# A change to a kernel

A Trainium2 kernel in raw Bass. Each change is traced through the code before it is run; then its result is given, and at the end why.

## The inputs

From the reference program:

~~~python
kernel_name = 'mk_gnn_resnorm_d2_gnn_r32_81ebd7'
~~~

The reference program's inputs, by name, type and shape:

~~~text
x: float32 [3125, 256]
src: int32 [53125]
dst: int32 [53125]
edge_attr_64: float32 [53125, 64]
edge_weight: float32 [53125]
L0_gnn_W1: float32 [256, 256]
L0_gnn_b1: float32 [256]
L0_gnn_W2: float32 [256, 256]
L0_gnn_b2: float32 [256]
L1_gnn_eps: float32 []
L1_gnn_ee_w1: float32 [64, 256]
L1_gnn_ee_b1: float32 [256]
L1_gnn_ee_w2: float32 [256, 256]
L1_gnn_ee_b2: float32 [256]
L1_gnn_w1: float32 [256, 1024]
L1_gnn_b1: float32 [1024]
L1_gnn_g1: float32 [1024]
L1_gnn_be1: float32 [1024]
L1_gnn_w2: float32 [1024, 1024]
L1_gnn_b2: float32 [1024]
L1_gnn_g2: float32 [1024]
L1_gnn_be2: float32 [1024]
L1_gnn_w3: float32 [1024, 256]
L1_gnn_b3: float32 [256]
L1_gnn_bn_g: float32 [256]
L1_gnn_bn_b: float32 [256]
~~~

## The kernel

This version passes the check below. Parts that the changes do not touch are left out, as marked.

~~~python
from contextlib import ExitStack
import concourse.bass as bass
from concourse import mybir
F32 = mybir.dt.float32
F32R = mybir.dt.float32r
I32 = mybir.dt.int32
ALU = mybir.AluOpType
ACT = mybir.ActivationFunctionType
AX_X = mybir.AxisListType.X
N, E, D, ED, H = 3125, 53125, 256, 64, 1024
P = 128
BLOCKS = -(-N // P)
TILES = E // N
LAST_ROWS = N - (BLOCKS - 1) * P
LAST_TILES = -(-E // P) - (BLOCKS - 1) * TILES
ROWS_PADDED = BLOCKS * P
EDGES_PADDED = BLOCKS * TILES * P
EDGES = [1, 4]
PAIRS = [(0, 2), (2, 2), (4, 2), (6, 2), (8, 2), (10, 2), (12, 2), (14, 2), (16, 1)]
NP = len(PAIRS)
# ... lines 21 to 26 stand in the diff
KH = H // 128
ROWS, LOW = 33, 32
LN_EPS = 1e-5
NORM_EPS = 1e-12
SLOPE = 0.2
SUMS = 10
def wait(eng, sem, value):
    if isinstance(value, int) and value <= 0:
        return
    eng.wait_ge(sem, value)
class Near:
    skewed = True
    def __init__(self, edge):
        self.edge = edge
        self.steps = [(-1, TILES - edge, edge), (0, 0, 4)] + [(0, j, m) for j, m in PAIRS[2:]] + [(1, 0, edge)]
# ... lines 42 to 47 stand in the diff
        if k < 2:
            return SUMS * (q - 1) + 2
        if PAIRS[k][0] + PAIRS[k][1] <= TILES - self.edge:
            return SUMS * (q - 1) + k + 1
        return SUMS * q + 1
OH_SLOTS = TILES + 2 * EDGES[-1]
OH_GROUPS = [(0, 0), (1, 1), (2, 3), (4, 5), (6, 8), (9, 9)]
class General:
    skewed = False
    @staticmethod
    def slot_free(q, k):
        return NP * q + k + 1
# ... lines 60 to 67 left out
def equal(dve, out_, lanes, which, m):
    for i in range(m):
        ins = dve.tensor_scalar(out_[:, i, :], lanes, which[:, i:i + 1], None, ALU.is_equal)
    return ins
def is_last(b):
    return isinstance(b, int) and b == BLOCKS - 1
def has_pair(b, k):
    return exists(b) and (k < LAST_PAIRS or not is_last(b))
def near_sum_steps(b):
    first = 1 if isinstance(b, int) and b == 0 else 0
    last = LAST_PAIRS if is_last(b) else SUMS
    return [c for c in range(first, last)]
def exists(b):
    return not isinstance(b, int) or 0 <= b < BLOCKS
def near_inc(b, c):
# ... lines 83 to 88 stand in the diff
                ee_w2, ee_b2, m_w1, m_b1, m_g1, m_be1, m_w2, m_b2, m_g2, m_be2, m_w3, m_b3, bn_g, bn_b,
                ident_in, out):
    x1_dram = nc.dram_tensor("x1_dram", (ROWS_PADDED, D), F32).ap()
    hbase_dram = nc.dram_tensor("hbase_dram", (ROWS_PADDED, D), F32).ap()
    table_dram = nc.dram_tensor("table_dram", (ROWS_PADDED, 2 * D), F32).ap()
    with ExitStack() as keep:
# ... lines 95 to 100 left out
        dst_f = sb("dst_f", [P, BLOCKS, TILES], F32)
        rel = sb("rel", [P, BLOCKS, TILES], F32)
        lane = sb("lane", [P, 3 * P], F32)
        level = sb("level", [1, 1], I32)
        src_all = sb("src_all", [P, BLOCKS * TILES], I32)
# ... lines 106 to 109 left out
        with ExitStack() as ca:
            def sa(name, shape, dt):
                return sb(name, shape, dt, ca)
            def ma(name):
                return sem(name)
            oh = sb("oh", [P, OH_SLOTS, P], F32R)
# ... lines 116 to 169 left out
            ps_w = psum("ps_w", [P, 512], ca)
            consts = ma("consts")
            edges_in = ma("edges_in")
            src_in, weight_in, we1_in = ma("src_in"), ma("weight_in"), ma("we1_in")
# ... lines 174 to 179 stand in the diff
            bad_ready, bad_total, level_ready = ma("bad_ready"), ma("bad_total"), ma("level_ready")
            rel_ready = ma("rel_ready")
            bias0_ready = ma("bias0_ready")
            edge_net = ma("edge_net")
            high = ma("high")
            message = ma("message")
            oh_ready = ma("oh_ready")
            summed = ma("summed")
            s_ready = ma("s_ready")
            s_turned = ma("s_turned")
            sT_ready = ma("sT_ready")
            dense = ma("dense")
            edge_dense = ma("edge_dense")
            dd = ma("dd")
            da = ma("da")
            dd_end = [ma(f"dd_end{n}") for n in range(ENDING)]
            da_end = [ma(f"da_end{n}") for n in range(ENDING)]
            x1_stored, hb_stored = ma("x1_stored"), ma("hb_stored")
            table_stored = ma("table_stored")
# ... lines 199 to 208 left out
            def after(eng, counter, b, n):
                made, at = counter(b)
                if exists(b):
                    wait(eng, made, at + n)
            def edge_bank(b):
                return ps_e[b - (BLOCKS - 3)] if isinstance(b, int) and b >= BLOCKS - 2 else ps_w
            def tile_cols(n, j, m=1):
                return bass.ds(n * TILES + j, m)
# ... lines 217 to 222 left out
        with ExitStack() as cb:
# ... lines 224 to 227 left out
            def place(address):
# ... lines 229 to 249 left out
            grow = s2("grow", [P, TILES, 2 * D], F32R)
# ... lines 251 to 279 left out
            got = [m2(f"got{j}") for j in range(TILES)]
            hb_in, x1_in = m2("hb_in"), m2("x1_in")
            oh2_ready = m2("oh2_ready")
            sum_done = m2("sum_done")
            h_ready = m2("h_ready")
# ... lines 285 to 294 left out
            fin = m2("fin")
# ... lines 296 to 300 left out
            FIN = 12
            X1_READ = 8
# ... lines 303 to 308 left out
        def _(sp):
            def load_attr(n, c):
                j, m = CHUNKS[c]
                sp.nop(nofuse=True)
                sp.dma_start(attr[0:ED, j * P:(j + m) * P],
                             attrT[:, bass.ds((n * TILES + j) * P, m * P)]).then_inc(attr_in[c], 16)
            sp.dma_start(dst_i[:, :, :].rearrange("p b j -> p (b j)"), dst).then_inc(edges_in, 16)
            sp.dma_start(src_all[:, :], src).then_inc(src_in, 16)
# ... lines 317 to 338 left out
            def load_near_attr(q, c):
                wait(sp, edge_net, NP * (q - 1) + 3 * c + 3)
                load_attr(q, c)
            def load_xs(b):
                wait(sp, s_ready, b)
                sp.nop(nofuse=True)
                sp.dma_start(xs[:, :], rows(x, b)).then_inc(xs_in, 16)
            def load_xT(b):
                wait(sp, dense, b)
                sp.nop(nofuse=True)
                sp.dma_start(xTb[:, :, :], xT[:, :, bass.ds(b * P, P)]).then_inc(xT_in, 16)
# ... lines 350 to 353 left out
            def store_table(b, par):
                wait(sp, table_stored, 16 * b)
                sp.nop(nofuse=True)
                wait(sp, x1_stored, 16 * b)
                sp.nop(nofuse=True)
                after(sp, dd_of, b, TABLE_MADE)
                sp.nop(nofuse=True)
                sp.dma_start(rows(table_dram, b), table[par][:, :, :].rearrange("p a d -> p (a d)").bitcast(F32))\
                  .then_inc(table_stored, 16)
                sp.dma_start(rows(x1_dram, b), x1[par][:, :]).then_inc(x1_stored, 16)
            def store_hb(b, par):
                wait(sp, hb_stored, 16 * b)
                sp.nop(nofuse=True)
                after(sp, dd_of, b, HB_MADE)
                sp.nop(nofuse=True)
                sp.dma_start(rows(hbase_dram, b), hb[par][:, :]).then_inc(hb_stored, 16)
            def store(b, par):
                store_table(b, par)
                store_hb(b, par)
            for c in range(1, 3):
                load_attr(0, c)
# ... lines 375 to 390 stand in the diff
                    else:
                        sp.dma_start(rows(out, b), res[:, :]).then_inc(out_stored, 16)
                def enter():
                    for source, at, width in ((m_b1, 0, H), (m_b2, H, H), (m_b3, 2 * H, D)):
                        sp.dma_start(bias[:, at:at + width], source).then_inc(bias_in, 16)
                    for tile, source in ((g1, m_g1), (be1, m_be1), (g2, m_g2), (be2, m_be2), (bng, bn_g), (bnb, bn_b)):
                        sp.dma_start(tile[:, :], source).then_inc(consts2, 16)
                    sp.wait_ge(x1_stored, 16 * BLOCKS)
# ... lines 399 to 409 stand in the diff
                        iteration(i)
                    with sp.Fori(3, BLOCKS - 1) as i:
                        iteration(i)
                    for i in range(BLOCKS - 1, BLOCKS + 2):
                        iteration(i)
# ... lines 415 to 423 stand in the diff
                    general_block(BLOCKS - 1)
                return near, general
            second_near, second_general = second_stage()
            with sp.If(lvl > 0):
# ... lines 428 to 433 left out
                for b in range(1, BLOCKS - 1):
# ... lines 435 to 438 left out
                    if not is_last(b + 1):
                        load_near_attr(b + 1, 2)
                    load_xT(b)
                    if exists(b - 2):
                        store(b - 2, b % 2)
# ... lines 444 to 457 left out
            with sp.Else():
# ... lines 459 to 466 left out
                def general_block(b):
# ... lines 468 to 470 left out
                    with sp.Fori(0, BLOCKS) as n:
                        for c in range(3):
                            sp.wait_ge(message, NP * (b * BLOCKS + n) + 3 * c + 3)
# ... lines 474 to 481 left out
        def _(pool):
            pool.iota(lane[:, :], [[1, 3 * P]], base=-P, channel_multiplier=0,
                      allow_small_or_imprecise_dtypes=True).then_inc(pool_ready, 1)
            pool.iota(base[:, :], [[P, BLOCKS], [0, TILES]], base=0, channel_multiplier=0,
# ... lines 486 to 490 left out
            def stage_idx(n, c):
                j0, m = CHUNKS[c]
                pool.tensor_copy(idx[c][:, :], src_all[:, tile_cols(n, j0, m)]).then_inc(idx_ready[c], 1)
            def gather_chunk(q, c, start=0):
                j0, m = CHUNKS[c]
                pool.wait_ge(idx_ready[c], q + 1 + (1 if start else 0))
                pool.nop(nofuse=True)
                for j in range(j0, j0 + m):
                    if j % 2 == 0:
                        wait(pool, message, start + NP * (q - 1) + j // 2 + 1)
                        pool.nop(nofuse=True)
# ... lines 502 to 507 stand in the diff
            for c in range(3):
                gather_chunk(0, c)
            pool.wait_ge(level_ready, 1)
            lvl = pool.value_load(level[0:1, 0:1])
            def near_gathers(q):
                for j in range(LAST_TILES if is_last(q) else TILES):
                    if j % 2 == 0:
                        pool.wait_ge(message, NP * (q - 1) + j // 2 + 1)
                        pool.nop(nofuse=True)
                    pool.indirect_dma_start(
# ... lines 518 to 523 stand in the diff
                    near_gathers(q)
                second_near(path)
            def general_program():
                for j in range(TILES):
                    pool.wait_ge(gathered[j], 16)
                def general_block(b):
                    with pool.Fori(0, BLOCKS) as n:
                        q = b * BLOCKS + n
                        for c in range(3):
                            pool.wait_ge(message, NP * q + 3 * c + 3)
                            stage_idx(n, c)
                            gather_chunk(q, c, NP)
# ... lines 536 to 539 left out
            def second_stage():
                def stage_idx(n, c):
                    j0, m = CHUNKS[c]
                    pool.tensor_copy(idx2[c][:, :], src_all[:, tile_cols(n, j0, m)]).then_inc(idx2_ready[c], 1)
                def gather_chunk(path, q, c):
                    j0, m = CHUNKS[c]
                    pool.wait_ge(idx2_ready[c], q + 1)
                    pool.nop(nofuse=True)
                    for j in range(j0, j0 + m):
                        if j % 2 == 0:
                            wait(pool, sum_done, path.slot_free(q, j // 2))
                            pool.nop(nofuse=True)
                        pool.indirect_dma_start(
# ... lines 553 to 573 stand in the diff
                    def general_block(b):
                        with pool.Fori(0, BLOCKS) as n:
                            q = b * BLOCKS + n
                            for c in range(3):
                                pool.wait_ge(sum_done, General.slot_free(q, (CHUNKS[c][0] + CHUNKS[c][1] - 1) // 2))
# ... lines 579 to 587 left out
        def _(pe):
# ... lines 589 to 595 left out
            def edge_layer(q, k, start=0):
                j0, m = PAIRS[k]
                pe.wait_ge(attr_in[k // 3], 16 * (q + 1 + (1 if start else 0)))
                wait(pe, message, start + NP * q + k - 2)
                for j in range(j0, j0 + m):
                    mm = pe.matmul(ps_e[k % 3][:, (j - j0) * D:(j - j0 + 1) * D],
                                   attr[:, j * P:(j + 1) * P], we1[:, :], start=True, stop=True)
                mm.then_inc(edge_net, 1)
            def add_tile(bank, j, slot, start, stop):
                pe.matmul(ps_sum[bank][:, :], oh[:, slot, :], msg[:, j, 0, :], start=start, stop=False,
                          skip_group_check=True)
                return pe.matmul(ps_sum[bank][:, :], oh[:, slot, :], msg[:, j, 1, :], start=False, stop=stop,
                                 skip_group_check=True)
            def near_step(path, b, c, bank):
                _, j0, m = path.steps[c]
                first, last = near_sum_steps(b)[0], near_sum_steps(b)[-1]
                if c == first:
                    wait(pe, s_ready, b - 1)
                pe.wait_ge(oh_ready, SUMS * b + c + 1)
                if 2 <= c <= NP - 1:
                    pe.wait_ge(message, NP * b + c + 1)
                elif c == 1 and first == 1:
                    pe.wait_ge(message, 2)
                elif c == SUMS - 1:
                    pe.wait_ge(message, NP * (b + 1) + (path.edge + 1) // 2)
                for j in range(j0, j0 + m):
                    mm = add_tile(bank, j, path.slot[c] + j - j0, c == first and j == j0,
                                  c == last and j == j0 + m - 1)
                mm.then_inc(summed, near_inc(b, c))
            def turn(b):
                pe.wait_ge(s_ready, b + 1)
                wait(pe, sT_ready, b)
                for n in range(4):
                    mm = pe.transpose(ps_t[:, n * P:(n + 1) * P], s_r[:, n * 128:(n + 1) * 128], ident[:, :])
                mm.then_inc(s_turned, 1)
            def products(b, part):
                k = part % KD
                if part < KD:
                    if isinstance(b, int) and b == 0 and k == 0:
# ... lines 635 to 641 left out
                elif part < 2 * KD:
                    if k == 0:
                        pe.wait_ge(sT_ready, b + 1)
                    mm = pe.matmul(ps_d[:, 0:D], sT[:, k * P:(k + 1) * P], w2T_sb[:, k, :], start=False,
                                   stop=(k == KD - 1))
                    if k == KD - 1:
                        mm.then_inc(dense, 1)
                else:
                    if k == 0 and edge_bank(b) is ps_w:
                        after(pe, dd_of, b - 1, HB_MADE)
                    elif k == 0:
                        pe.wait_ge(message, NP * (BLOCKS - 1) + b - (BLOCKS - 3) + 1)
                    mm = pe.matmul(edge_bank(b)[:, 0:D], sT[:, (KD + k) * P:(KD + k + 1) * P], we2[:, k, :],
                                   start=(k == 0), stop=(k == KD - 1))
                    if k == KD - 1:
                        mm.then_inc(edge_dense, 1)
# ... lines 658 to 673 left out
            def near_program(path):
# ... lines 675 to 681 left out
                before, last = BLOCKS - 2, BLOCKS - 1
# ... lines 683 to 703 left out
            def general_program():
                pe.wait_ge(consts, N_CONST)
                pe.wait_ge(prep, 3)
                pe.matmul(ps_sum[0][:, 0:D], zero_oh[:, :], eb1[:, :], start=True, stop=True,
                          skip_group_check=True).then_inc(summed, NP)
                def general_block(b):
                    wait(pe, s_ready, b)
# ... lines 711 to 714 left out
                    with pe.Fori(0, BLOCKS) as n:
                        q = b * BLOCKS + n
                        for k, (j0, m) in enumerate(PAIRS):
                            edge_layer(q, k, NP)
                            pe.wait_ge(oh_ready, NP * q + k + 1)
                            pe.wait_ge(message, NP * (q + 1) + k + 1)
                            for j in range(j0, j0 + m):
                                mm = add_tile(0, j, j, False, False)
                            mm.then_inc(summed, 1)
# ... lines 724 to 729 left out
            def second_stage():
                def enter(made):
                    pe.wait_ge(*made)
                    pe.wait_ge(prep2, 2)
                    for bank in [ps_z[layer][:, n, :] for layer in range(2) for n in range(2)] + [ps_y[:, :]]:
                        for half in range(2):
                            mm = pe.matmul(bank[:, half * D:(half + 1) * D], zero2[:, :], zrow[:, :], start=half == 0,
                                           stop=half == 1, skip_group_check=True)
                    mm.then_inc(banks_written, 1)
                def add_tile(j, slot, start, stop):
                    pe.matmul(ps_s[:, 0:D], oh[:, slot, :], grow[:, j, 0:D], start=start, stop=False,
# ... lines 741 to 757 stand in the diff
                    for k in range(KD):
                        mm = pe.transpose(ps_tr[:, 0, k * P:(k + 1) * P], h[:, k * 128:(k + 1) * 128], ident[:, :])
                    mm.then_inc(h_turned, 1)
                def three(acc, left, right, stop):
                    for a, b in ((0, 0), (0, 1), (1, 0)):
                        mm = pe.matmul(acc, left[a], right[b], start=False, stop=stop and a == 1,
                                       skip_group_check=True)
                    return mm
                def layer1(b, n):
# ... lines 767 to 770 left out
                    for k in range(KD):
                        mm = three(ps_z[0][:, n, :], [hT[:, a, k * P:(k + 1) * P] for a in range(2)],
                                   [w[:, k, cols] for w in (w1_high, w1_low)], k == KD - 1)
                    mm.then_inc(z_done[0], 1)
                def layer2(b, n):
                    pe.wait_ge(z_open[1][n], b + 1)
                    cols = slice(n * 512, (n + 1) * 512)
                    for k in range(KH):
                        if n == 0 and k % 4 == 0:
                            pe.wait_ge(a_ready[0], 2 * b + k // 4 + 1)
                        mm = three(ps_z[1][:, n, :], [a1[:, a, k, :] for a in range(2)],
                                   [w[:, k, cols] for w in (w2_high, w2_low)], k == KH - 1)
                    mm.then_inc(z_done[1], 1)
                def layer3(b, half):
                    if half == 0:
                        pe.wait_ge(y_open, b + 1)
                    pe.wait_ge(a_ready[1], 2 * b + half + 1)
                    for k in range(half * KH // 2, (half + 1) * KH // 2):
                        mm = three(ps_y[:, 0:D], [a2[:, a, k, :] for a in range(2)],
                                   [w[:, k, :] for w in (w3_high, w3_low)], k == KH - 1)
                    if half == 1:
                        mm.then_inc(y_done, 1)
                def turn_z(path, layer, b, half):
                    if layer == 0:
                        pe.wait_ge(hT_ready, b + 1)
                        wait(pe, relu_out[1], 2 * (b - 1) + half + 1)
                    else:
                        pe.wait_ge(relu_out[0], 2 * b + half + 1)
                        if path.skewed and exists(b + 1):
                            pe.wait_ge(hT_ready, b + 2)
                    pe.wait_ge(zn_ready[layer][half], b + 1)
                    for c in range(4):
                        k = 4 * half + c
                        mm = pe.transpose(ps_tr[:, half, c * P:(c + 1) * P], zn[:, k * 128:(k + 1) * 128],
                                          ident[:, :])
                    mm.then_inc(turned2[layer], 1)
# ... lines 807 to 813 stand in the diff
                        turn_h(path, i)
                    if exists(i - 1):
                        layer2(i - 1, 1)
                    for c in steps:
                        if c < SPLIT_SUM and not starts(i):
                            near_step(path, i + 1, c)
# ... lines 820 to 826 left out
                    for c in steps:
                        if SPLIT_SUM <= c < LAST_SUM and not starts(i):
                            near_step(path, i + 1, c)
# ... lines 830 to 850 left out
                def general_program():
                    enter((dd, DD * BLOCKS))
                    pe.wait_ge(w_ready, N_SPLIT)
                    pe.matmul(ps_s[:, 0:D], zero2[:, :], zrow[:, :], start=True, stop=True,
                              skip_group_check=True).then_inc(sum_done, NP)
                    def general_block(b):
                        wait(pe, h_ready, b)
                        pe.matmul(ps_s[:, 0:D], zero2[:, :], zrow[:, :], start=True, stop=False,
                                  skip_group_check=True)
                        with pe.Fori(0, BLOCKS) as n:
                            q = b * BLOCKS + n
                            for k, (j0, m) in enumerate(PAIRS):
                                pe.wait_ge(oh2_ready, NP * q + k + 1)
                                for j in range(j0, j0 + m):
                                    pe.wait_ge(got[j], 16 * (q + 1))
                                    mm = add_tile(j, j, False, False)
                                mm.then_inc(sum_done, 1)
# ... lines 868 to 891 left out
        def _(act):
# ... lines 893 to 900 left out
            def highs(path, q, n, k):
                j0, m = PAIRS[k]
                wait(act, summed, path.slot_free(q, k))
# ... lines 904 to 907 left out
                act.wait_ge(edge_net, NP * q + k + 1)
# ... lines 909 to 911 left out
            def turned(b):
                act.wait_ge(s_turned, b + 1)
                wait(act, edge_dense, b)
# ... lines 915 to 931 left out
            def near_block(path, b, par):
                for s in range(NP):
                    q, k = (b, s + LEAD) if s + LEAD < NP else (b + 1, s + LEAD - NP)
                    if has_pair(q, k) and not (is_last(q) and k >= LEAD - 1):
                        highs(path, q, q, k)
                    if exists(b - 2) and s == 0:
                        norm(b - 2)
                    if exists(b - 1) and s == 3:
# ... lines 940 to 946 stand in the diff
            def near_program(path):
                for k in range(LEAD):
                    highs(path, 0, 0, k)
# ... lines 950 to 954 left out
                before, last = BLOCKS - 2, BLOCKS - 1
# ... lines 956 to 958 left out
                highs(path, last, last, 2)
                turned(before)
                deviation(before - 1)
                highs(path, last, last, 3)
# ... lines 963 to 966 left out
                act.wait_ge(edge_net, NP * last + LAST_PAIRS)
# ... lines 968 to 990 left out
            def second_stage():
# ... lines 992 to 995 left out
                def open_z(layer, b, n):
                    wait(act, zn_ready[layer][n], b)
# ... lines 998 to 1000 left out
                def open_y(b):
                    wait(act, fin, FIN * (b - 1) + 1)
                    act.activation(ps_y[:, 0:D], bias[:, 2 * H:2 * H + D], ACT.Copy).then_inc(y_open, 1)
                def h_high(b):
                    act.wait_ge(h_turned, b + 1)
                    wait(act, z_done[0], 2 * b)
# ... lines 1007 to 1011 left out
                def normalize(layer, b):
                    act.wait_ge(ln[layer], LN * (b + 1))
                    if layer == 0:
                        wait(act, turned2[1], 2 * b)
# ... lines 1016 to 1019 left out
                def relu(layer, b, half):
                    gg, bb = ((g1, be1), (g2, be2))[layer]
                    if half == 0:
                        wait(act, a_ready[layer], 2 * b)
                    act.wait_ge(turned2[layer], 2 * b + half + 1)
                    for c in range(4):
                        k = 4 * half + c
                        ins = act.activation(aF[layer][:, k, :], ps_tr[:, half, c * P:(c + 1) * P], ACT.Relu,
                                             bias=bb[:, k:k + 1], scale=gg[:, k:k + 1])
                    ins.then_inc(relu_out[layer], 1)
                def finish_std(b, n):
                    act.wait_ge(fin, FIN * b + (3, 10)[n])
# ... lines 1032 to 1100 left out
        def _(dve):
# ... lines 1102 to 1112 left out
            for n, edge in enumerate(EDGES):
# ... lines 1114 to 1120 left out
                dve.scalar_tensor_tensor(bad[:, n, :, lim:TILES], rel[:, :, lim:TILES], float(2 * P),
                                         bad[:, n, :, lim:TILES], ALU.is_ge, ALU.add).then_inc(prep, 1)
# ... lines 1123 to 1134 left out
            def constants():
# ... lines 1136 to 1144 left out
                for row in (0, LOW):
                    dve.tensor_copy(bias0[row:row + 1, :], b0_sum[row:row + 1, :]).then_inc(prep, 1)
                dve.wait_ge(prep, n_prep + 9)
                dve.tensor_tensor(bias0[LOW:ROWS, :], b0_sum[LOW:ROWS, :], bias0[LOW:ROWS, :].bitcast(F32),
# ... lines 1149 to 1164 stand in the diff
                dve.scalar_tensor_tensor(msg[:, j, 1, 0:D], raw[:, j, :], w_sb[:, tile_cols(n, j)],
                                         msg[:, j, 0, 0:D].bitcast(F32), ALU.mult, ALU.subtract)
            def low_edge(k):
                j0, m = PAIRS[k]
                dve.scalar_tensor_tensor(msg[:, j0:j0 + m, 1, D:2 * D],
                                         ps_e[k % 3][:, 0:m * D].rearrange("p (j d) -> p j d", d=D), 0.0,
                                         msg[:, j0:j0 + m, 0, D:2 * D].bitcast(F32), ALU.max, ALU.subtract)\
                   .then_inc(message, 1)
            def take_s(b, steps, bank):
                dve.wait_ge(summed, steps)
                dve.wait_ge(xs_in, 16 * (b + 1))
                wait(dve, s_turned, b)
                dve.scalar_tensor_tensor(s_r[:, 0:D], xs[:, :], 1.0, ps_sum[bank][:, 0:D], ALU.add, ALU.mult)
                dve.tensor_tensor(s_r[:, D:2 * D], ps_sum[bank][:, D:2 * D], r0[:, :], ALU.add).then_inc(s_ready, 1)
            def tail(b, n, par, lag=1):
                made, at = dd_of(b)
                act_made, act_at = da_of(b)
                if n == 1:
                    dve.wait_ge(dense, b + 1)
                    dve.wait_ge(act_made, act_at + 1)
                    ins = dve.tensor_tensor(o[:, :], ps_d[:, 0:D], ol[:, :], ALU.max)
                elif n == 2:
                    dve.wait_ge(act_made, act_at + 3)
                    ins = dve.tensor_scalar(st[:, 2:3], st[:, 1:2], NORM_EPS, None, ALU.max)
                elif n == 3:
                    dve.wait_ge(made, at + 2)
                    ins = dve.reciprocal(st[:, 3:4], st[:, 2:3])
                elif n == X_READ:
                    dve.wait_ge(made, at + 3)
                    dve.wait_ge(xr_in, 16 * (b + 1))
                    ins = dve.scalar_tensor_tensor(y[:, :], o[:, :], st[:, 3:4], xr[:, :], ALU.mult, ALU.add)
                elif n == 5:
                    dve.wait_ge(made, at + 4)
                    ins = dve.bn_stats(bn6[:, :], y[:, :])
                elif n == 6:
                    dve.wait_ge(made, at + 5)
                    dve.nop(nofuse=True)
                    ins = dve.bn_aggr(st[:, 3:5], bn6[:, :])
                elif n == 7:
                    dve.wait_ge(act_made, act_at + 4)
                    ins = dve.reciprocal(st[:, 6:7], st[:, 5:6])
                elif n == 8:
                    dve.wait_ge(made, at + 7)
                    wait(dve, x1_stored, 16 * (b - lag))
                    wait(dve, table_stored, 16 * (b - lag))
                    ins = dve.tensor_scalar(x1[par][:, :], y[:, :], st[:, 3:4], st[:, 6:7], ALU.subtract, ALU.mult)
                elif n == 9:
                    dve.wait_ge(made, at + 8)
                    ins = dve.tensor_tensor(tb[:, :], x1[par][:, :], eb2[:, :], ALU.add)
                elif n == TABLE_MADE:
                    dve.wait_ge(act_made, act_at + DA)
                    ins = dve.tensor_tensor(table[par][:, 1, :], tb[:, :], table[par][:, 0, :].bitcast(F32),
                                            ALU.subtract)
                elif n == 11:
                    dve.wait_ge(made, at + 9)
                    ins = dve.scalar_tensor_tensor(u[:, :], x1[par][:, :], eps_t[:, :], tb[:, :], ALU.mult, ALU.add)
                else:
                    dve.wait_ge(made, at + 11)
                    dve.wait_ge(edge_dense, b + 1)
# ... lines 1224 to 1234 stand in the diff
                        tail(b - 1, TAIL_1[s, place], 1 - bank)
# ... lines 1236 to 1259 stand in the diff
                    for j in range(PAIRS[k][0], PAIRS[k][0] + PAIRS[k][1]):
                        low_neighbour(0, j)
                    low_edge(k)
                near_oh(path, 0, 1)
                near_oh(path, 0, 2)
# ... lines 1265 to 1271 left out
                before, last = BLOCKS - 2, BLOCKS - 1
                near_block(path, before - 1, 0)
                near_block(path, before, 1, range(NP - 1))
                def messages(k):
                    dve.wait_ge(high, NP * last + k + 1)
                    low_neighbour(last, 2 * k)
                    low_neighbour(last, 2 * k + 1)
                    low_edge(k)
                def tails(b, first, end):
                    for n in range(first, end):
                        tail(b, n, b % 2)
# ... lines 1283 to 1289 stand in the diff
                tails(before - 1, 10, 11)
                tails(before, 1, 2)
                take_s(last, SUMS * BLOCKS, 0)
                tails(before, 2, 7)
                tails(before - 1, 11, DD + 1)
                tails(before, 7, 10)
                tails(last, 1, 2)
                tails(before, 10, 12)
                tails(last, 2, 7)
                tails(before, 12, DD + 1)
                tails(last, 7, DD + 1)
            def general_program():
                constants()
                dve.memset(bad[0:1, 0:1, 0:1, 0:1], 0.0).then_inc(message, NP)
                def general_block(b):
                    with dve.Fori(0, BLOCKS) as n:
                        q = b * BLOCKS + n
                        for k, (j0, m) in enumerate(PAIRS):
                            dve.wait_ge(summed, NP * q + k + 1)
                            equal(dve, oh[:, j0:j0 + m, :], lane[:, P:2 * P], dst2[:, tile_cols(n, j0, m)], m)\
                                .then_inc(oh_ready, 1)
                            dve.wait_ge(high, NP * q + k + 1)
# ... lines 1312 to 1314 left out
                    dve.wait_ge(oh_ready, NP * BLOCKS * (b + 1))
# ... lines 1316 to 1318 left out
                    take_s(b, NP * BLOCKS * (b + 1) + NP, 0)
# ... lines 1320 to 1324 left out
            def second_stage():
# ... lines 1326 to 1328 left out
                def weight_lows(first, end):
                    for n in range(first, end):
                        whole, high_part, low_part = pieces[n]
                        dve.wait_ge(w_high, n + 1)
# ... lines 1333 to 1348 stand in the diff
                    wait(dve, h_turned, b)
                    dve.tensor_tensor(h[:, :], ps_s[:, 0:D], hbx[:, :], ALU.add).then_inc(h_ready, 1)
                def h_low(b):
                    dve.wait_ge(hT_high, b + 1)
# ... lines 1353 to 1357 left out
                def aggregate(out_, in_, s, value):
                    dve.wait_ge(s, value)
                    dve.nop(nofuse=True)
# ... lines 1361 to 1368 left out
                def normalize(layer, b):
                    if layer == 0:
                        wait(dve, turned2[1], 2 * b)
# ... lines 1372 to 1376 left out
                def split(layer, b, half):
                    a = (a1, a2)[layer]
                    if layer == 0:
                        wait(dve, z_done[1], 2 * b)
                    else:
                        wait(dve, y_done, b)
                    ks = slice(4 * half, 4 * half + 4)
                    dve.wait_ge(relu_out[layer], 2 * b + half + 1)
                    dve.tensor_copy(a[:, 0, ks, :], aF[layer][:, ks, :]).then_inc(split_high[layer], 1)
                    dve.wait_ge(split_high[layer], 2 * b + half + 1)
                    dve.tensor_tensor(a[:, 1, ks, :], aF[layer][:, ks, :], a[:, 0, ks, :].bitcast(F32), ALU.subtract)\
                       .then_inc(a_ready[layer], 1)
                def step(b, n, ins):
                    ins.then_inc(fin, 1)
                    dve.wait_ge(fin, FIN * b + n)
# ... lines 1392 to 1406 left out
                def finish3(b):
                    dve.wait_ge(fstd, 2 * b + 2)
                    step(b, 11, dve.reciprocal(fm[:, 7:8], fm[:, 3:4]))
                    wait(dve, out_stored, 16 * b)
                    dve.tensor_scalar(res[:, :], v[:, :], fm[:, 4:5], fm[:, 7:8], ALU.subtract, ALU.mult)\
                       .then_inc(fin, 1)
                def starts(i):
                    return isinstance(i, int) and i == 0
                def iteration(path, i):
# ... lines 1416 to 1445 left out
                        split(0, i, 0)
                        split(0, i, 1)
                    if exists(i + 1):
# ... lines 1449 to 1456 stand in the diff
                    for i in range(-1, 3):
                        iteration(path, i)
                    with dve.Fori(3, BLOCKS - 2) as i:
# ... lines 1460 to 1462 left out
                def general_program():
                    enter()
                    weight_lows(0, N_SPLIT)
# ... lines 1466 to 1468 left out
                    def general_block(b):
                        with dve.Fori(0, BLOCKS) as n:
                            q = b * BLOCKS + n
                            for k, (j0, m) in enumerate(PAIRS):
                                dve.wait_ge(sum_done, NP * q + k + 1)
                                equal(dve, oh[:, j0:j0 + m, :], lane[:, P:2 * P], dst2[:, tile_cols(n, j0, m)], m)\
                                    .then_inc(oh2_ready, 1)
                        dve.wait_ge(oh2_ready, NP * BLOCKS * (b + 1))
# ... lines 1477 to 1546 left out
~~~

## The check

Each version is built for the chip and then run in the instruction-level simulator with its race detector on. The run must end, and the outputs must be finite and agree with the reference within bounds. A version can fail by a data race, a semaphore race, a deadlock, NaN or inf, wrong values, a read of memory that it has not written, or a refusal by the build. The simulator fills memory that was never written with NaN and refuses most reads of bytes that still belong to an earlier tile.

## Change 1, to the kernel above

~~~diff
--- before.py
+++ after.py
@@ -21,6 +21,7 @@
 LAST_PAIRS = LAST_TILES // 2
 assert LAST_TILES % 2 == 0
 LEAD = 3
+AHEAD = 4
 ENDING = 3
 CHUNKS = [(0, 6), (6, 6), (12, 5)]
 KD = D // 128
@@ -42,6 +43,17 @@
         self.slot = [0]
         for _, _, m in self.steps:
             self.slot.append(self.slot[-1] + m)
+    def fills(self, p, j):
+        early = j < LAST_TILES or j >= TILES - self.edge
+        return p + 1 if early else p
+    def row_free(self, p, k):
+        if p == 0:
+            return 0
+        if k < 2:
+            return SUMS * (p - 1) + 2
+        if PAIRS[k][0] + PAIRS[k][1] <= TILES - self.edge:
+            return 0 if p == 1 and k >= LAST_PAIRS else SUMS * (p - 1) + k + 1
+        return 1 if p == 1 else SUMS * p + 1
     def slot_free(self, q, k):
         if isinstance(q, int) and q == 0:
             return 0
@@ -83,6 +95,18 @@
     if isinstance(b, int) and b == 0 and c == 1:
         return 2
     if is_last(b) and c == LAST_PAIRS - 1:
+        return SUMS - c
+    return 1
+def block_at(p):
+    return BLOCKS - 1 if isinstance(p, int) and p == 0 else p - 1
+def sum_steps_at(p):
+    first = 1 if isinstance(p, int) and p == 1 else 0
+    last = LAST_PAIRS if isinstance(p, int) and p == 0 else SUMS
+    return [c for c in range(first, last)]
+def sum_inc_at(p, c):
+    if isinstance(p, int) and p == 1 and c == 1:
+        return 2
+    if isinstance(p, int) and p == 0 and c == LAST_PAIRS - 1:
         return SUMS - c
     return 1
 def gnn_program(nc, x, xT, src, dst, weight, attrT, w1T, w2T, bias01, bias02, eps_in, ee_w1, ee_b1row, ee_b1,
@@ -174,6 +198,7 @@
             idx_ready = [ma(f"idx_ready{c}") for c in range(3)]
             attr_in = [ma(f"attr_in{c}") for c in range(3)]
             gathered = [ma(f"gathered{j}") for j in range(TILES)]
+            issued = ma("issued")
             xs_in, xr_in, xT_in = ma("xs_in"), ma("xr_in"), ma("xT_in")
             pool_ready = ma("pool_ready")
             prep = ma("prep")
@@ -375,16 +400,16 @@
             sp.wait_ge(level_ready, 1)
             lvl = sp.value_load(level[0:1, 0:1])
             def second_stage():
-                def load_hb(b):
-                    wait(sp, h_ready, b)
+                def load_hb(p, b):
+                    wait(sp, h_ready, p)
                     sp.nop(nofuse=True)
                     sp.dma_start(hbx[:, :], rows(hbase_dram, b)).then_inc(hb_in, 16)
-                def load_x1(b):
-                    wait(sp, fin, FIN * (b - 1) + X1_READ)
+                def load_x1(p, b):
+                    wait(sp, fin, FIN * (p - 1) + X1_READ)
                     sp.nop(nofuse=True)
                     sp.dma_start(x1f[:, :], rows(x1_dram, b)).then_inc(x1_in, 16)
-                def store(b):
-                    sp.wait_ge(fin, FIN * (b + 1))
+                def store(p, b):
+                    sp.wait_ge(fin, FIN * (p + 1))
                     sp.nop(nofuse=True)
                     if is_last(b):
                         sp.dma_start(out[b * P:N, :], res[0:LAST_ROWS, :]).then_inc(out_stored, 16)
@@ -399,11 +424,11 @@
                     sp.wait_ge(hb_stored, 16 * BLOCKS)
                 def iteration(i):
                     if exists(i + 1):
-                        load_hb(i + 1)
+                        load_hb(i + 1, block_at(i + 1))
                     if exists(i - 1):
-                        load_x1(i - 1)
+                        load_x1(i - 1, block_at(i - 1))
                     if exists(i - 2):
-                        store(i - 2)
+                        store(i - 2, block_at(i - 2))
                 def near():
                     enter()
                     for i in range(-1, 3):
@@ -415,9 +440,9 @@
                 def general():
                     enter()
                     def general_block(b):
-                        load_hb(b)
-                        load_x1(b)
-                        store(b)
+                        load_hb(b, b)
+                        load_x1(b, b)
+                        store(b, b)
                     general_block(0)
                     with sp.Fori(1, BLOCKS - 1) as b:
                         general_block(b)
@@ -502,6 +527,7 @@
                     pool.indirect_dma_start(
                         out=raw[:, j, :], out_offset=None, in_=x,
                         in_offset=bass.IndirectOffsetOnAxis(ap=idx[c][:, j - j0:j - j0 + 1], axis=0),
+                        engine_sem=None if start else issued,
                     ).then_inc(gathered[j], 16)
             for c in range(3):
                 stage_idx(0, c)
@@ -518,6 +544,7 @@
                         out=raw[:, j, :], out_offset=None, in_=x,
                         in_offset=bass.IndirectOffsetOnAxis(
                             ap=src_all[:, q * TILES + j:q * TILES + j + 1], axis=0),
+                        engine_sem=issued,
                     ).then_inc(gathered[j], 16)
             def near_program(path):
                 for q in range(1, BLOCKS):
@@ -553,21 +580,28 @@
                             out=grow[:, j, :].bitcast(F32), out_offset=None, in_=table_dram,
                             in_offset=bass.IndirectOffsetOnAxis(ap=idx2[c][:, j - j0:j - j0 + 1], axis=0),
                         ).then_inc(got[j], 16)
-                def near_gathers(path, q):
-                    for j in range(LAST_TILES if is_last(q) else TILES):
-                        if j % 2 == 0 and path.slot_free(q, j // 2) > 0:
-                            pool.wait_ge(sum_done, path.slot_free(q, j // 2))
-                            pool.nop(nofuse=True)
-                        pool.indirect_dma_start(
-                            out=grow[:, j, :].bitcast(F32), out_offset=None, in_=table_dram,
-                            in_offset=bass.IndirectOffsetOnAxis(
-                                ap=src_all[:, q * TILES + j:q * TILES + j + 1], axis=0),
-                        ).then_inc(got[j], 16)
+                def row_gather(path, p, b, j):
+                    if path.row_free(p, j // 2) > 0:
+                        pool.wait_ge(sum_done, path.row_free(p, j // 2))
+                        pool.nop(nofuse=True)
+                    pool.indirect_dma_start(
+                        out=grow[:, j, :].bitcast(F32), out_offset=None, in_=table_dram,
+                        in_offset=bass.IndirectOffsetOnAxis(
+                            ap=src_all[:, b * TILES + j:b * TILES + j + 1], axis=0),
+                    ).then_inc(got[j], 16)
                 def near_program(path):
                     pool.wait_ge(table_stored, 16 * BLOCKS)
                     pool.wait_ge(edge_dense, BLOCKS)
-                    for q in range(BLOCKS):
-                        near_gathers(path, q)
+                    last = BLOCKS - 1
+                    for j in range(TILES - path.edge, TILES):
+                        row_gather(path, 0, last - 1, j)
+                    for j in range(LAST_TILES):
+                        row_gather(path, 0, last, j)
+                    for p in range(1, BLOCKS):
+                        for j in range(TILES):
+                            row_gather(path, p, block_at(p), j)
+                    for j in range(path.edge):
+                        row_gather(path, BLOCKS, last, j)
                 def general_program():
                     pool.wait_ge(table_stored, 16 * BLOCKS)
                     pool.wait_ge(edge_dense, BLOCKS)
@@ -741,17 +775,20 @@
                               skip_group_check=True)
                     return pe.matmul(ps_s[:, 0:D], oh[:, slot, :], grow[:, j, D:2 * D], start=False, stop=stop,
                                      skip_group_check=True)
-                def near_step(path, b, c):
+                def near_step(path, p, c):
                     span, j0, m = path.steps[c]
-                    first, last = near_sum_steps(b)[0], near_sum_steps(b)[-1]
+                    first, last = sum_steps_at(p)[0], sum_steps_at(p)[-1]
                     if c == first:
-                        wait(pe, h_ready, b)
-                    pe.wait_ge(oh2_ready, SUMS * b + c + 1)
+                        wait(pe, h_ready, p)
+                    pe.wait_ge(oh2_ready, SUMS * p + c + 1)
                     for j in range(j0, j0 + m):
-                        pe.wait_ge(got[j], 16 * (b + span + 1))
+                        if isinstance(p, int) and p == 0:
+                            pe.wait_ge(got[j], 16)
+                        else:
+                            pe.wait_ge(got[j], 16 * path.fills(p + span, j))
                         mm = add_tile(j, path.slot[c] + j - j0, c == first and j == j0,
                                       c == last and j == j0 + m - 1)
-                    mm.then_inc(sum_done, near_inc(b, c))
+                    mm.then_inc(sum_done, sum_inc_at(p, c))
                 def turn_h(path, b):
                     pe.wait_ge(h_ready, b + 1)
                     wait(pe, relu_out[0 if path.skewed else 1], 2 * b)
@@ -807,7 +844,7 @@
                 def starts(i):
                     return isinstance(i, int) and i == 0
                 def iteration(path, i):
-                    steps = near_sum_steps(i + 1) if exists(i + 1) else []
+                    steps = sum_steps_at(i + 1) if exists(i + 1) else []
                     if exists(i - 1):
                         layer2(i - 1, 0)
                     if exists(i):
@@ -940,7 +977,7 @@
                         turned(b - 1)
                     if exists(b - 2) and s == 4:
                         deviation(b - 2)
-                    if exists(b - 2) and s == 6:
+                    if exists(b - 2) and s == 5:
                         table_high(b - 2, par)
                     if exists(b - 1) and s == 7:
                         leak(b - 1)
@@ -1149,16 +1186,18 @@
                                   ALU.subtract).then_inc(bias0_ready, 1)
                 dve.tensor_scalar(eps_t[:, :], eps_raw[:, :], 1.0, None, ALU.add).then_inc(prep, 1)
                 dve.wait_ge(prep, n_prep + 10)
-            def near_oh(path, b, group):
-                steps = [c for c in range(OH_GROUPS[group][0], OH_GROUPS[group][1] + 1) if c in near_sum_steps(b)]
-                if not steps:
+            def near_oh(path, b, c, half=None):
+                if c not in near_sum_steps(b):
                     return
-                wait(dve, summed, SUMS * (b - 1) + steps[-1] + 1)
-                span, j0, _ = path.steps[steps[0]]
-                m = sum(path.steps[c][2] for c in steps)
-                equal(dve, oh[:, path.slot[steps[0]]:path.slot[steps[0]] + m, :],
-                      lane[:, (1 - span) * P:(2 - span) * P], rel2[:, tile_cols(b + span, j0, m)], m)\
-                    .then_inc(oh_ready, sum(near_inc(b, c) for c in steps))
+                span, j0, m = path.steps[c]
+                first, end = {None: (0, m), 0: (0, m // 2), 1: (m // 2, m)}[half]
+                if half != 1:
+                    wait(dve, summed, SUMS * (b - 1) + c + 1)
+                ins = equal(dve, oh[:, path.slot[c] + first:path.slot[c] + end, :],
+                            lane[:, (1 - span) * P:(2 - span) * P], rel2[:, tile_cols(b + span, j0 + first, end - first)],
+                            end - first)
+                if end == m:
+                    ins.then_inc(oh_ready, near_inc(b, c))
             rel2 = rel[:, :, :].rearrange("p b j -> p (b j)")
             dst2 = dst_f[:, :, :].rearrange("p b j -> p (b j)")
             def low_neighbour(n, j):
@@ -1224,11 +1263,13 @@
                     wait(dve, hb_stored, 16 * (b - lag))
                     ins = dve.tensor_tensor(hb[par][:, :], edge_bank(b)[:, 0:D], u[:, :], ALU.add)
                 ins.then_inc(made, 1)
-            TAIL_1 = {(8, 0): 1}
-            TAIL_2 = {(1, 1): 2, (1, 2): 3, (3, 0): 4, (3, 1): 5, (3, 2): 6, (4, 2): 7, (5, 0): 8, (5, 2): 9,
-                      (6, 2): 10, (7, 0): 11, (7, 1): 12}
-            OH_THIS = {2: 3, 4: 4, 5: 5}
-            OH_NEXT = {6: 0, 7: 1, 8: 2}
+            TAIL_1 = {(8, 1): 1}
+            TAIL_2 = {(1, 1): 2, (1, 2): 3, (2, 0): 4, (3, 1): 5, (3, 2): 6, (4, 1): 7, (4, 2): 8, (4, 3): 9,
+                      (6, 0): 10, (6, 1): 11, (7, 1): 12}
+            def follow(q, k):
+                tiles = TILES * q + PAIRS[k][0] + PAIRS[k][1] + AHEAD
+                if not isinstance(q, int) or tiles <= TILES * (BLOCKS - 1) + LAST_TILES:
+                    dve.wait_ge(issued, tiles)
             def near_block(path, b, bank, places=range(NP)):
                 def fill(s, place):
                     if exists(b - 1) and (s, place) in TAIL_1:
@@ -1236,24 +1277,32 @@
                     if exists(b - 2) and (s, place) in TAIL_2:
                         tail(b - 2, TAIL_2[s, place], bank)
                 for s in places:
-                    if s in OH_THIS:
-                        near_oh(path, b, OH_THIS[s])
                     q, k = (b, s + LEAD) if s + LEAD < NP else (b + 1, s + LEAD - NP)
                     j0, m = PAIRS[k]
                     if has_pair(q, k):
+                        follow(q, k)
+                    if s <= 5:
+                        near_oh(path, b, s + 3)
+                    if s == 5:
+                        near_oh(path, b, SUMS - 1)
+                    if s >= 6 and exists(b + 1):
+                        if s == 6:
+                            near_oh(path, b + 1, 0)
+                        if s <= 7:
+                            near_oh(path, b + 1, 1, s - 6)
+                        else:
+                            near_oh(path, b + 1, 2)
+                    if has_pair(q, k):
                         dve.wait_ge(high, NP * q + k + 1)
-                        low_neighbour(q, j0)
+                        for j in range(j0, j0 + m):
+                            low_neighbour(q, j)
                     fill(s, 0)
-                    if has_pair(q, k) and m == 2:
-                        low_neighbour(q, j0 + 1)
-                    fill(s, 1)
                     if has_pair(q, k):
                         low_edge(k)
-                    fill(s, 2)
+                    for place in range(1, 4):
+                        fill(s, place)
                     if s == 1 and exists(b - 1):
                         take_s(b - 1, SUMS * b, 1 - bank)
-                    if s in OH_NEXT and exists(b + 1):
-                        near_oh(path, b + 1, OH_NEXT[s])
             def near_program(path):
                 for k in range(LEAD):
                     dve.wait_ge(high, k + 1)
@@ -1283,7 +1332,8 @@
                 tails(before - 1, 1, 2)
                 take_s(before, SUMS * last, 1)
                 tails(before - 1, 2, 7)
-                near_oh(path, last, OH_NEXT[NP - 1])
+                near_oh(path, last, 2)
+                near_oh(path, last, 3)
                 messages(2)
                 tails(before - 1, 7, 10)
                 messages(3)
@@ -1333,16 +1383,16 @@
                         dve.tensor_tensor(low_part, whole, high_part.bitcast(F32), ALU.subtract).then_inc(w_ready, 1)
                 rel2 = rel[:, :, :].rearrange("p b j -> p (b j)")
                 dst2 = dst_f[:, :, :].rearrange("p b j -> p (b j)")
-                def near_oh(path, b, group):
-                    steps = [c for c in range(OH_GROUPS[group][0], OH_GROUPS[group][1] + 1) if c in near_sum_steps(b)]
+                def near_oh(path, p, group):
+                    steps = [c for c in range(OH_GROUPS[group][0], OH_GROUPS[group][1] + 1) if c in sum_steps_at(p)]
                     if not steps:
                         return
-                    wait(dve, sum_done, SUMS * (b - 1) + steps[-1] + 1)
+                    wait(dve, sum_done, SUMS * (p - 1) + steps[-1] + 1)
                     span, j0, _ = path.steps[steps[0]]
                     m = sum(path.steps[c][2] for c in steps)
                     equal(dve, oh[:, path.slot[steps[0]]:path.slot[steps[0]] + m, :],
-                          lane[:, (1 - span) * P:(2 - span) * P], rel2[:, tile_cols(b + span, j0, m)], m)\
-                        .then_inc(oh2_ready, sum(near_inc(b, c) for c in steps))
+                          lane[:, (1 - span) * P:(2 - span) * P], rel2[:, tile_cols(block_at(p) + span, j0, m)], m)\
+                        .then_inc(oh2_ready, sum(sum_inc_at(p, c) for c in steps))
                 def take_h(b, steps):
                     dve.wait_ge(sum_done, steps)
                     dve.wait_ge(hb_in, 16 * (b + 1))
@@ -1449,8 +1499,7 @@
                         take_h(i + 1, SUMS * (i + 2))
                 def near_program(path):
                     enter()
-                    weight_lows(0, 2)
-                    for group in range(1, len(OH_GROUPS)):
+                    for group in range(len(OH_GROUPS)):
                         near_oh(path, 0, group)
                         weight_lows(2 * group, 2 * group + 2)
                     dve.wait_ge(consts2, 96)
~~~

### Trace

1. The diff, hunk by hunk.
- `AHEAD = 4`: a constant used by `follow`.
- `Near.fills` and `Near.row_free`: counts for `got[j]` and `sum_done`.
- `block_at`, `sum_steps_at`, `sum_inc_at`: second stage order, last block first.
- `issued`: a new semaphore, given as `engine_sem` on the first-stage gathers.
- SP `load_hb`, `load_x1`, `store`: position p and block b are separated.
- Pool `row_gather`: a new fill order of `grow`.
- PE second-stage `near_step` and `steps`: indexed by p.
- ACT: `table_high` moves from s 6 to s 5.
- DVE first stage: `near_oh` per step, `TAIL_1`, `TAIL_2`, `follow`, the order in `near_block`, and the ending.
- DVE second stage: `near_oh` by p; the `weight_lows` loop starts at group 0.

2. Constants: BLOCKS = 25, TILES = 17, LAST_TILES = 416 - 408 = 8, LAST_PAIRS = 4, NP = 9, SUMS = 10. The steps are 0 = previous tail, 1 = tiles 0-3, 2..8 = pairs 2..8, 9 = next block's first `edge` tiles.

3. Do the sums still total 10 per position? At p = 0, steps 0..3 add 1, 1, 1 and `SUMS - c` = 7, giving 10. At p = 1 (block 0), step 1 adds 2 and steps 2..9 add 8, giving 10. From p = 2 each of ten steps adds 1. `oh2_ready` sums the same increments: p = 0 gives 1, 1, 8; p = 1 gives 2, 2, 2, 3, 1. Closed.

4. Do the `got` counts match the fills? At p = 0 the Pool fills 17-edge..16 from block 23 and 0..7 from block 24. Each p from 1 to 24 fills all 17, and p = 25 fills 0..edge-1 from block 24.
- Tile 0 at p = 1 is its second fill, and `fills(1,0)` = 2.
- Tile 8 at p = 1 is its first, and `fills` = 1.
- Tile 16 at p = 1 is its second, = 2, which step 0 of p = 2 awaits as `fills(2-1,16)`.
- Step 9 of p = 24 awaits `fills(25,0)` = 26, the final gather.
- At p = 0, span -1 would be wrong in the formula, but `pe.wait_ge(got[j], 16)` replaces it.

5. Can a row be overwritten before its readers finish?
- Tiles 0-3: their last reader is step 1 of p-1. For p = 1 the wait is 2, for p = 2 it is 12 (step 1 of p = 1 adds two), for p = 25 it is 242. Step 9 of p-2 is earlier.
- Middle pair k: the reader is step k of p-1, and `SUMS * (p - 1) + k + 1` is that. At p = 1, k = 3 the wait of 4 is met by the jump from 3 to 10.
- Rows 8 upward outside the tail have no earlier fill at p = 1, so 0 is right.
- Tail: at p = 1 the wait is 1, step 0 of p = 0. Later it is `SUMS * p + 1`, step 0 of p. With edge 4, pair 6 ends at 14 > 13, so tiles 12 and 13 wait too.

Could the tail wait cycle? Step 0 of p needs only fills of p-1. Step 9 of p-1 needs early tiles of p, issued before the tail. No cycle. Each refill follows the PE read that awaited the former count, so `got` is unambiguous.

6. SP blocks: p = 0 is an int at i = -1, 1 and 2, giving block 24 and `res[0:LAST_ROWS, :]`. In `Fori(3, BLOCKS - 1)`, `load_hb(i + 1, block_at(i + 1))` reads row i up to 23, and stores start at row 0. The final ints store positions 22..24, blocks 21..23. All 25 blocks are stored. `x1_stored` and `hb_stored` at 16 * BLOCKS are still awaited before entry.

7. `weight_lows`: six groups give 0-2 through 10-12, the same range as the removed call plus five groups. Could p = 0 write `oh` while the first stage reads it? `take_s(last, SUMS * BLOCKS, 0)` on the same DVE has waited for all first-stage sums. Closed.

8. Does `follow` deadlock? (q,k) awaits 17q + 2k + 6 issues (17q + 21 at k = 8). For k up to 5 the furthest tile is 2k+5 of block q, whose Pool wait is message 9(q-1)+k+3, already made; at k = 6 and 7 it is tile 0 and tile 2 of q+1, messages 9q+1 and 9q+2, already made too. At k = 8 it is tile 3 of q+1, message 9q+2, while DVE has made 9q+8. At (24,1) the target is 416, exactly the total, and its last gather needs message 211 of 216 made. `messages` has no follow. What `engine_sem` adds per gather is not in any printed line; the code plainly counts one per tile.

9. First-stage one-hots: block b makes 3..8 at s = 0..5, 9 at s 5, then (b+1, 0), both halves of 1, and 2. Before the first block, 1 and 2 are made; after the shortened last place list, 2 and 3 are. Half 0 does not increment; half 1 has end == 4 and does. Thus each step increments once, and the last block's step 3 adds 7. The wait at s for step s+3 of b-1 needs its message, made one block earlier. Step 9 at s 5 awaits 10b, needing messages of (b,0) and (b,1), made earlier. No cycle.

10. The order inside a place changed: one-hots now precede `low_edge`. Did `oh_ready` cover a message? Step 1 of block b+1 has no message wait when `first` is 0. Formerly its one-hot followed `low_edge(b+1,1)`; now it precedes it. With edge 4, step 9 of b waits `NP * (b + 1) + 2` first, covering tiles 0-3. With edge 1 that wait is only +1, so tiles 2-3 then rest on other PE waits. `edge_layer` at k >= 4 would supply message 2, but the interleave in `near_program` is left out. This is an exposed place only for `Near(1)`; the input's path is not printed.

11. Tails: 7 at (4,1) waits ACT `deviation` at s 4, which needs tail 6 at (3,2). Tail 9 is at (4,3), before `table_high` at ACT s 5; tail 10 at (6,0) follows it. ACT issues `highs` first in each place, so no cycle there. Tail 4 at (2,0) is earlier, and needs `xr_in`; the SP placement of that load is left out. Tail 8 needs stores of b-3, whose last producer was (7,1) of the previous block. Tail 1 skipped at s 8 is done by `tails(before - 1, 1, 2)`.

12. Weighing: the second-stage reorder closes numerically at both ends. The riskiest new access is step 1's read of `msg` tiles 2-3 before `low_edge`; for edge 4 it is closed by `pe.wait_ge(message, NP * (b + 1) + (path.edge + 1) // 2)`. For edge 1 a data race remains possible but is not shown. A pass is the likelier forecast.

Verdict before the run: it passes the check (chance of passing: 66 in 100).

### Result

The version failed with a data race.

~~~text
RaceCondition: Single-core race (core 0)
READ(msg) without proper synchronization with prior op WRITE(msg) which is Activation instruction #762, but this READ is only synchronized with Activation instructions through #761.
Prior Instruction I-15667 : ACT Activation wait:S[gathered2]>=400 out=[dt.float32r@msg_set+2048:[[17408, 128], [1, 256]]] in=[dt.float32@raw_set+512:[[4352, 128], [1, 256]], 0, dt.float32@w_sb_set+410:[[425, 128], [1, 1]], 0] func=ActivationFunctionType.Copy 
Current Instruction I-10244 :  PE Matmult out=[dt.float32@ps_sum0_set:[[512, 128], [1, 512]]] in=[dt.float32r@msg_set+2048:[[17408, 128], [1, 512]], dt.float32r@oh_set+384:[[3200, 128], [1, 128]]] start_tensor_calc=False stop_tensor_calc=False tile_size=(128, 128) tile_position=(0, 0) 
~~~

## Trying a fix

Step 10 found it. The PE reads `msg+2048`, tile 2, with `oh+384`, slot 3: step 1 of `Near(1)`. The ACT write uses weight column 410 = 24 * 17 + 2, block 24. Step 1 must itself await message `NP * b + 2`, whatever the one-hot order.

~~~diff
--- before.py
+++ after.py
@@ -647,8 +647,6 @@
                     wait(pe, s_ready, b - 1)
                 pe.wait_ge(oh_ready, SUMS * b + c + 1)
-                if 2 <= c <= NP - 1:
+                if 1 <= c <= NP - 1:
                     pe.wait_ge(message, NP * b + c + 1)
-                elif c == 1 and first == 1:
-                    pe.wait_ge(message, 2)
                 elif c == SUMS - 1:
                     pe.wait_ge(message, NP * (b + 1) + (path.edge + 1) // 2)
~~~

At c = 1 the wait is `NP * b + 2`, the count `low_edge` makes for pair 1 after both `high` and the low parts; at block 0 it stays 2. The former one-hot of step 1 already followed that message, so the PE regains its old dependency and a new cycle is unlikely. Step 0 reads pairs finished by s 5, before its one-hot at s 6. Left-out interleaving, the moved tails or `issued` could still hide a second fault. Chance of passing: 83 in 100.

The patched version passed the check.

The run confirms that the race is gone and that no second fault shows in the simulator; the patched version was not run on a chip. The patch cures the fault and keeps the early one-hots, giving up only the PE's start on step 1 before pair 1's message. Under edge 4 the wait is already met. "Step 1 must itself await message `NP * b + 2`, whatever the one-hot order" is too strong: making the one-hot after `low_edge` supplied the same order.

## Why change 1 failed

A one-hot's `oh_ready` vouches only for what its engine finished, or had waited for, before it. In the passing kernel `OH_NEXT` made step 1's one-hot after `low_edge` of pair 1, so `oh_ready` also covered both halves of tiles 2 and 3 of `msg`. The change moved that one-hot ahead of `dve.wait_ge(high, NP * q + k + 1)`, and in block 24 nothing took over the cover under edge 1.

The Trainium skill's architecture page says unsynchronised engines touching the same memory are a real hazard, so on a chip stale `msg` could enter the sum (not run).

The trace in hindsight. Step 10 found the exposed place and let it go: "`edge_layer` at k >= 4 would supply message 2, but the interleave in `near_program` is left out." It was not checked that every block has a pair k >= 4. `LAST_PAIRS = LAST_TILES // 2` is 4, so block 24 has none, as `has_pair` shows, and the largest wait `start + NP * q + k - 2` there is 216 + 1 = 217. Step 9 of block 23 also gives 217, so in block 24 no printed PE wait ahead of step 1 reaches 218 (steps 2 and 3 wait for 219 and 220, but come after it). The edge part of `products` for block 23 also waits for 218; its place in the ending is left out, and the reported race shows that it does not cover this read. `EDGES = [1, 4]` builds a path with edge 1. Step 12 then called the race "not shown" and let edge 4 close the riskiest access.

Step 8's "211 of 216 made" is off by one: before `low_edge(24,1)`, 217 messages have been made. The conclusion about deadlock holds. Step 11's "Tail 8 needs stores of b-3" is also one block too late: for the tail of block b-2, `wait(dve, x1_stored, 16 * (b - lag))` with lag 1 counts b-3 stores, which are blocks 0 to b-4. Its conclusion holds too, since the true need is weaker.

To carry over. When a semaphore increment moves ahead of other work on its engine, list what else its waiters learned from it, and check that a remaining wait reaches that count in every block and for every parameter, the short last block and the smallest parameter included.
